# A change to a kernel

A Trainium2 kernel in Tile for eight cores. Each change is traced through the code before it is run; then its result is given, and at the end why.

## The inputs

From the reference program:

~~~python
kernel_name = 'mk_conv_preact_d2_conv_nchw768_32eb48'
~~~

The reference program's inputs, by name, type and shape, before any split over the cores:

~~~text
x: bfloat16 [2, 768, 64, 64]
L0_conv_in_proj_w: bfloat16 [1536, 768]
L0_conv_conv_w: bfloat16 [1536, 1, 3, 3]
L0_conv_conv_b: bfloat16 [1536]
L0_conv_x_proj_w: bfloat16 [56, 1536]
L0_conv_dt_w: bfloat16 [1, 1536, 48]
L0_conv_dt_b: bfloat16 [1, 1536]
L0_conv_A_log: bfloat16 [1, 1536, 4]
L0_conv_D_param: bfloat16 [1, 1536]
L0_conv_ln_g: bfloat16 [1536]
L0_conv_ln_b: bfloat16 [1536]
L0_conv_out_proj_w: bfloat16 [768, 1536]
L1_conv_W_qkv: bfloat16 [768, 768]
L1_conv_W_out: bfloat16 [768, 768]
L1_conv_temp: bfloat16 [12, 1]
~~~

## The kernel

This version passes the check below.

~~~python
import concourse.bass as bass
import concourse.tile as tile
from concourse import mybir
from contextlib import ExitStack
BF = mybir.dt.bfloat16
F32 = mybir.dt.float32
AF = mybir.ActivationFunctionType
ALU = mybir.AluOpType
AX = mybir.AxisListType
ET = mybir.EngineType
G8 = [list(range(8))]
H = 512
HALVES = [[0], [1, 2], [3, 4], [5, 6], [7]]
TU = [len(h) * H for h in HALVES]
NU = len(TU)
BASE = [sum(TU[:k]) for k in range(NU)]
TO = [t // 8 for t in TU]
OFF = [b // 8 for b in BASE]
LA = 2
def input_shard_spec():
    q = ("core_b", "hbm")
    return {
        "L0_conv_in_proj_w": (q, None),
        "L0_conv_conv_w": (q, None, None, None),
        "L0_conv_conv_b": (q,),
        "L0_conv_x_proj_w": (None, q),
        "L0_conv_dt_w": (None, q, None),
        "L0_conv_dt_b": (None, q),
        "L0_conv_A_log": (None, q, None),
        "L0_conv_D_param": (None, q),
    }
def kernel(tc: tile.TileContext, ins: dict, outs: list) -> None:
    with tc.manual_schedule(engines={ET.PE, ET.Activation, ET.DVE, ET.Pool, ET.SP}):
        body(tc, ins, outs)
def body(tc, ins, outs):
    nc = tc.nc
    PE, V, S, P, SY = nc.tensor, nc.vector, nc.scalar, nc.gpsimd, nc.sync
    x = ins["x"].rearrange("b c h w -> b c (h w)")
    out = outs[0].rearrange("b c h w -> b c (h w)")
    def gather(dst, src, repeat, kind="repeat"):
        with tc.collective(replica_groups=G8, shared_outs=[dst], sems=1) as cc:
            (recv,) = cc.sems
            inc = cc.remote_dma_broadcast_einops(dst, src, remote_sem=recv, **{kind: repeat})
            cc.wait_inc(recv, inc, acquire=[dst])
    es = ExitStack()
    cst = es.enter_context(tc.tile_pool(name="cst", bufs=1))
    wrk = es.enter_context(tc.tile_pool(name="wrk", bufs=2))
    drm = es.enter_context(tc.tile_pool(name="drm", bufs=2, space=bass.MemoryType.DRAM))
    pp = es.enter_context(tc.psum_pool(name="pp", bufs=2))
    def psum(tag, shape=(128, H), dtype=F32):
        return pp.tile(list(shape), dtype, name=tag, tag=tag, bufs={"cv": 3, "ms": 1}.get(tag, 2))
    pid_sy = SY.snap(SY.partition_id())
    bsy = SY.snap(pid_sy // 4)
    inw = wrk.tile([128, 3, 768], BF, name="inw", tag="u")
    xt = [wrk.tile([128, 6, H], BF, name="xt0", tag="u"),
          wrk.tile([128, 6, H], BF, name="xt1", tag="yb", bufs=1)]
    xk = x.rearrange("b (k p) l -> b p k l", p=128)
    for h in range(2):
        for b in range(2):
            SY.dma_start(out=xt[b][:, 3 * h:3 * h + 3], in_=xk[b, :, 3 * h:3 * h + 3, bass.ds(pid_sy * H, H)])
    def small(shape, src, name, dtype=BF):
        t = cst.tile(shape, dtype, name=name)
        S.dma_start(out=t[:], in_=src)
        return t
    with nc.allow_non_contiguous_dma("small parameter loads"):
        cw_b = small([128, 3, 9], ins["L0_conv_conv_w"].rearrange("(j p) o a b -> p j (o a b)", p=128), "cw_b")
        cb_b = small([128, 3], ins["L0_conv_conv_b"].rearrange("(j p) -> p j", p=128), "cb_b")
        xpw = small([56, 384], ins["L0_conv_x_proj_w"][:, :], "xpw")
        dtw = small([128, 3, 48], ins["L0_conv_dt_w"].rearrange("o (j p) r -> p (o j) r", p=128), "dtw")
        dtb_b = small([128, 3], ins["L0_conv_dt_b"].rearrange("o (j p) -> p (o j)", p=128), "dtb_b")
        al_b = small([128, 3, 4], ins["L0_conv_A_log"].rearrange("o (j p) n -> p (o j) n", p=128), "al_b")
        dp_b = small([128, 3], ins["L0_conv_D_param"].rearrange("o (j p) -> p (o j)", p=128), "dp_b")
        tp_b = small([128, 12], ins["L1_conv_temp"].rearrange("h o -> (h o)").partition_broadcast(128), "tp_b")
    SY.dma_start(out=inw[:], in_=ins["L0_conv_in_proj_w"].rearrange("(j p) c -> p j c", p=128))
    xc = {}
    def load_x(c):
        xc[c] = wrk.tile([128, 6, H], BF, name="xc")
        SY.dma_start(out=xc[c][:], in_=xk[bass.ds(bsy, 1), :, :, c * H:(c + 1) * H].rearrange("b p k l -> p (b k) l"))
    load_x(0)
    load_x(1)
    pid_v = V.partition_id()
    bv = V.snap(pid_v // 4)
    pid_t = PE.partition_id()
    bt4 = PE.snap((pid_t // 4) * 4)
    ident = cst.tile([128, 128], BF, name="ident")
    identf = cst.tile([128, 128], F32, name="identf")
    for t in (ident, identf):
        P.memset(t[:], 1.0)
        P.affine_select(out=t[:], in_=t[:], compare_op=ALU.is_equal, fill=0.0, base=0,
                        pattern=[[-1, 128]], channel_multiplier=1)
    def band(shape, pattern, cm, width, val, name, dtype=F32, pool=None):
        t = pool[0].tile(shape, dtype, name=name, **pool[1]) if pool else cst.tile(shape, dtype, name=name)
        P.memset(t[:], val)
        P.affine_select(out=t[:], in_=t[:], compare_op=ALU.is_ge, fill=0.0, base=0,
                        pattern=pattern, channel_multiplier=cm)
        P.affine_select(out=t[:], in_=t[:], compare_op=ALU.is_ge, fill=0.0, base=width - 1,
                        pattern=[[-a, n] for a, n in pattern], channel_multiplier=-cm)
        return t
    eg = band([128, 6, 32], [[128, 6], [-24, 32]], 1, 24, 1.0 / 192.0, "eg")
    egt = band([32, 768], [[1, 768]], -24, 24, 1.0, "egt")
    ones_b = cst.tile([128, 1], BF, name="ones_b")
    P.memset(ones_b[:], 1.0)
    nhalf = cst.tile([128, 4], F32, name="nhalf")
    P.memset(nhalf[:], -0.5)
    def group_affine(mva, n, name):
        st = cst.tile([128, 6, n, 2], F32, name=name + "_s")
        V.tensor_reduce(st[:].rearrange("p k b s -> p (k b s)"), mva[:].rearrange("p r f -> p f r"), AX.X, ALU.add)
        g_ps = psum("ms", [32, n, 2])
        for k in range(6):
            PE.matmul(g_ps[:], eg[:, k, :], st[:, k], start=(k == 0), stop=(k == 5))
        g = cst.tile([32, n, 2], F32, name=name + "_g")
        V.tensor_copy(g[:], g_ps[:])
        v = cst.tile([32, n], F32, name=name + "_v")
        V.tensor_tensor(v[:], g[:, :, 0], g[:, :, 0], ALU.mult)
        V.tensor_tensor(v[:], g[:, :, 1], v[:], ALU.subtract)
        V.tensor_scalar(v[:], v[:], 0.0, 1e-5, ALU.max, ALU.add)
        r = cst.tile([32, n, 2], F32, name=name + "_r")
        P.tensor_tensor(r[:, :, 0], v[:], nhalf[0:32, 0:n], ALU.pow)
        V.scalar_tensor_tensor(r[:, :, 1], g[:, :, 0], -1.0, r[:, :, 0], ALU.mult, ALU.mult)
        o_ps = psum("ms", [128, 6, n, 2])
        for k in range(6):
            PE.matmul(o_ps[:, k], egt[:, k * 128:(k + 1) * 128], r[:], start=True, stop=True)
        o = cst.tile([128, 6, n, 2], F32, name=name + "_o")
        V.tensor_copy(o[:], o_ps[:])
        return o
    def square_mean(mv, n):
        tmp = wrk.tile([128, 12], F32, name="mtmp")
        V.tensor_tensor(tmp[:, 0:n], mv[:, :, 0], mv[:, :, 0], ALU.mult)
        V.tensor_tensor(mv[:, :, 1], mv[:, :, 1], tmp[:, 0:n], ALU.add)
    mv = cst.tile([128, 12, 2], F32, name="mv")
    nd = 8
    scr = wrk.tile([128, H], BF, name="scr", tag="db", bufs=3)
    for i in range(nd, 12):
        k, b = divmod(i, 2)
        S.activation(scr[:], xt[b][:, k], AF.Copy, scale=1.0 / H, accum_out=mv[:, i, 0:1])
        S.activation(scr[:], xt[b][:, k], AF.Square, scale=float(H) ** -0.5, accum_out=mv[:, i, 1:2])
    bs = cst.tile([128, 8, 6], F32, name="bs")
    for i in range(nd):
        k, b = divmod(i, 2)
        V.bn_stats(bs[:, i], xt[b][:, k])
        V.bn_aggr(mv[:, i], bs[:, i])
    square_mean(mv[:, 0:nd], nd)
    mva = cst.tile([128, 8, 24], F32, name="mva")
    gather(mva[:], mv[:].rearrange("p k s -> p (k s)"), "R p f -> S p R f")
    inT = wrk.tile([128, 6, 384], BF, name="inT", tag="de")
    for k in range(6):
        tp = psum("ya", [128, 384], BF)
        for j in range(3):
            PE.transpose(tp[:, j * 128:(j + 1) * 128], inw[:, j, k * 128:(k + 1) * 128], ident[:])
        S.copy(inT[:, k], tp[:])
    def to_f32(t, shape, name):
        o = cst.tile(shape, F32, name=name)
        V.tensor_copy(o[:], t[:])
        return o
    cw = to_f32(cw_b, [128, 3, 9], "cw")
    cb = to_f32(cb_b, [128, 3], "cb")
    dtb = to_f32(dtb_b, [128, 3], "dtb")
    dp = to_f32(dp_b, [128, 3], "dp")
    dg = cst.tile([128, 3, 9, 128], BF, name="dg")
    dD = cst.tile([128, 3, 128], BF, name="dD")
    for j in range(3):
        for t in range(9):
            V.tensor_scalar(dg[:, j, t], ident[:], cw[:, j, t:t + 1], None, ALU.mult)
    xpT = cst.tile([128, 3, 56], BF, name="xpT")
    dtT = cst.tile([48, 384], BF, name="dtT")
    tp = psum("ya", [128, 3, 56], BF)
    for j in range(3):
        PE.transpose(tp[:, j], xpw[:, j * 128:(j + 1) * 128], ident[0:56, 0:56])
    S.copy(xpT[:], tp[:])
    tp = psum("ya", [48, 384], BF)
    for j in range(3):
        PE.transpose(tp[:, j * 128:(j + 1) * 128], dtw[:, j], ident[:])
    S.copy(dtT[:], tp[:])
    ga1 = group_affine(mva, 2, "g1")
    own = cst.tile([128, 6, 1, 2], F32, name="own")
    V.tensor_copy(own[:], ga1[:, :, bass.ds(bv, 1), :])
    inS = cst.tile([128, 6, 384], BF, name="inS")
    for k in range(6):
        V.tensor_scalar(inS[:, k], inT[:, k], own[:, k, 0, 0:1], None, ALU.mult)
    tb = cst.tile([128, 6], BF, name="tb")
    V.tensor_copy(tb[:], own[:, :, 0, 1])
    ib = cst.tile([128, 3], F32, name="ib")
    def in_bias():
        ps = psum("ms", [128, 3])
        for j in range(3):
            for k in range(6):
                PE.matmul(ps[:, j:j + 1], inT[:, k, j * 128:(j + 1) * 128], tb[:, k:k + 1], start=(k == 0), stop=(k == 5))
        V.tensor_copy(ib[:], ps[:])
    A = cst.tile([128, 3, 4], F32, name="A")
    xp, u, xd, dgx, de, Bc, xs = {}, {}, {}, {}, {}, {}, {}
    unit_of = {i: (k, n) for k in range(NU) for n, i in enumerate(HALVES[k])}
    def in_proj(i, j):
        if j == 0:
            xp[i] = wrk.tile([128, 3, 10, 66], BF, name="xp")
            P.memset(xp[i][:, :, :, 0:66:65], 0.0)
            if i == 0:
                P.memset(xp[i][:, :, 0, :], 0.0)
            if i == 7:
                P.memset(xp[i][:, :, 9, :], 0.0)
        ps = psum("mm")
        for k in range(6):
            PE.matmul(ps[:], inS[:, k, j * 128:(j + 1) * 128], xc[i][:, k], start=(k == 0), stop=(k == 5))
        if i == 0 and j == 0:
            in_bias()
        S.activation(xp[i][:, j, 1:9, 1:65], ps[:].rearrange("p (a b) -> p a b", b=64),
                     AF.Identity, bias=ib[:, j:j + 1])
        if j == 2:
            if i > 0:
                P.tensor_copy(xp[i - 1][:, :, 9, 1:65], xp[i][:, :, 1, 1:65])
                P.tensor_copy(xp[i][:, :, 0, 1:65], xp[i - 1][:, :, 8, 1:65])
            if i + 2 < 8:
                load_x(i + 2)
    cvp = {}
    def conv(i, j):
        k, s = unit_of[i]
        if j == 0 and s == 0:
            u[k] = wrk.tile([128, 3, TU[k]], BF, name="u")
        ps = cvp[j] = psum("cv")
        for t in range(9):
            dy, dx = divmod(t, 3)
            PE.matmul(ps[:].rearrange("p (a b) -> p a b", b=64), dg[:, j, t],
                      xp[i][:, j, dy:dy + 8, dx:dx + 64], start=(t == 0), stop=(t == 8))
        if j == 2:
            for jj in range(3):
                S.activation(u[k][:, jj, s * H:(s + 1) * H], cvp[jj][:], AF.Silu, bias=cb[:, jj:jj + 1])
    def xproj(i):
        k, s = unit_of[i]
        ps = psum("ms", [56, H])
        for j in range(3):
            PE.matmul(ps[:], xpT[:, j], u[k][:, j, s * H:(s + 1) * H], start=(j == 0), stop=(j == 2))
        xd[i] = wrk.tile([56, H], BF, name="xd")
        S.copy(xd[i][:], ps[:])
        dgx[i] = wrk.tile([56, 8, H], BF, name="dgx", bufs=1)
        gather(dgx[i][:], xd[i][:], "R p f -> S p R f")
    def xsum(i):
        k, s = unit_of[i]
        if s == 0:
            Bc[k] = [wrk.tile([128, TU[k]], BF, name="Bc%d" % n) for n in range(8)]
        xs[i] = wrk.tile([56, H], BF, name="xs")
        ps = psum("ms", [56, H])
        for r in range(4):
            PE.matmul(ps[:], ident[0:56, 0:56], dgx[i][:, bass.ds(bt4 + r, 1), :].rearrange("p o f -> p (o f)"),
                      start=(r == 0), stop=(r == 3))
        S.copy(xs[i][:], ps[:])
        bcd = drm.tile([8, H], BF, name="bcd")
        SY.dma_start(out=bcd[:], in_=xs[i][48:56, :])
        for n in (0, 4, 1, 5, 2, 6, 3, 7):
            SY.dma_start(out=Bc[k][n][:, s * H:(s + 1) * H], in_=bcd[n, :].partition_broadcast(128))
    def dtproj(i):
        k, s = unit_of[i]
        if s == 0:
            de[k] = wrk.tile([128, 3, TU[k]], BF, name="de")
        ps = [psum("cv") for _ in range(3)]
        for j in range(3):
            PE.matmul(ps[j][:], dtT[:, j * 128:(j + 1) * 128], xs[i][0:48, :], start=True, stop=True)
        for j in range(3):
            S.activation(de[k][:, j, s * H:(s + 1) * H], ps[j][:], AF.Softplus, bias=dtb[:, j:j + 1])
    hs = cst.tile([128, 12], F32, name="hs")
    V.memset(hs[:], 0.0)
    steps = [(k, j, n) for k in range(NU) for j in range(3) for n in range(4)]
    NS = len(steps)
    dA, db, hh, gg, dus, ya, yb, yr = {}, {}, {}, {}, {}, {}, {}, {}
    def ahead(s):
        k, j, n = steps[s]
        t = TU[k]
        if n == 0:
            dus[j] = wrk.tile([128, t], BF, name="du")
            V.tensor_tensor(dus[j][:], de[k][:, j], u[k][:, j], ALU.mult)
        dA[s] = wrk.tile([128, t], F32, name="dA", bufs=3)
        S.activation(dA[s][:], de[k][:, j], AF.Exp, scale=A[:, j, n:n + 1])
        db[s] = wrk.tile([128, t], BF, name="db", bufs=3)
        P.tensor_tensor(db[s][:], dus[j][:], Bc[k][n][:], ALU.mult)
    def scan(s):
        k, j, n = steps[s]
        hh[s] = wrk.tile([128, TU[k]], BF, name="hh", bufs=3)
        V.tensor_tensor_scan(hh[s][:], dA[s][:], db[s][:], hs[:, 4 * j + n:4 * j + n + 1], ALU.mult, ALU.add)
    def cmul(s):
        k, j, n = steps[s]
        t = TU[k]
        gg[s] = wrk.tile([128, t], BF, name="g", bufs=3)
        V.tensor_tensor(gg[s][:], hh[s][:], Bc[k][4 + n][:], ALU.mult)
        P.tensor_copy(hs[:, 4 * j + n:4 * j + n + 1], hh[s][:, t - 1:t])
    def yacc(s):
        k, j, n = steps[s]
        hv = range(TU[k] // H)
        if n == 0:
            if j == 0:
                yb[k] = wrk.tile([128, 8, 3, TO[k]], BF, name="yb", bufs=1)
            ya[j] = [psum("ya") for _ in hv]
            for h in hv:
                PE.matmul(ya[j][h][:], dD[:, j], u[k][:, j, h * H:(h + 1) * H], start=True, stop=False)
        for h in hv:
            PE.matmul(ya[j][h][:], ident[:], gg[s][:, h * H:(h + 1) * H], start=False, stop=(n == 3))
        if n == 3:
            r = H // TO[k]
            for h in hv:
                S.copy(yb[k][:, r * h:r * h + r, j, :], ya[j][h][:].rearrange("p (s t) -> p s t", t=TO[k]))
            if j == 2:
                yr[k] = wrk.tile([128, 8, 3, TO[k]], BF, name="yr", bufs=1)
                gather(yr[k][:], yb[k][:], "R p S c f -> S p R c f", "rearrange")
    xr = cst.tile([128, 6, 2, 512], BF, name="xr")
    owT = cst.tile([128, 12, 768], BF, name="owT")
    wb = cst.tile([128, 6], F32, name="wb")
    stg = {}
    def ow_load():
        gb = wrk.tile([128, 2, 1536], BF, name="gbc", tag="yr", bufs=1)
        stg["g"], stg["b"] = gb[:, 0], gb[:, 1]
        SY.dma_start(out=stg["g"], in_=ins["L0_conv_ln_g"][:].partition_broadcast(128))
        SY.dma_start(out=stg["b"], in_=ins["L0_conv_ln_b"][:].partition_broadcast(128))
    def ow_nat(m):
        stg[m] = wrk.tile([128, 1536], BF, name="nat", tag="dA", bufs=3)
        SY.dma_start(out=stg[m][:], in_=ins["L0_conv_out_proj_w"][m * 128:(m + 1) * 128, :])
    def ow_prep(m):
        nat = stg[m]
        pr = wrk.tile([128, 1536], BF, name="owp", tag="sq", bufs=1)
        P.tensor_tensor(pr[:], nat[:], stg["b"], ALU.mult)
        S.activation(pr[:], pr[:], AF.Copy, accum_out=wb[:, m:m + 1])
        sm = wrk.tile([128, 1], F32, name="owm")
        V.scalar_tensor_tensor(nat[:], nat[:], 1.0, stg["g"], ALU.mult, ALU.mult, accum_out=sm[:])
        V.tensor_scalar(sm[:], sm[:], -1.0 / 1536.0, None, ALU.mult)
        V.tensor_scalar(nat[:], nat[:], sm[:], None, ALU.add)
        for a, b in ((0, 8), (8, 12)):
            tp = psum("ya", [128, b - a, 128], BF)
            for k in range(a, b):
                PE.transpose(tp[:, k - a], nat[:, k * 128:(k + 1) * 128], ident[:])
            S.copy(owT[:, a:b, m * 128:(m + 1) * 128], tp[:])
    def xr_load(k):
        for b in range(2):
            SY.dma_start(out=xr[:, :, b, OFF[k]:OFF[k] + TO[k]], in_=xk[b, :, :, bass.ds(pid_sy * TO[k] + BASE[k], TO[k])])
    bs2 = cst.tile([128, 6, 2, NU, 6], F32, name="bs2")
    op = {}
    def op_sq(k, part):
        if part == 0:
            op["sq"] = wrk.tile([128, 8, 3, TO[k]], BF, name="sq", bufs=1)
        a, b = 2 * part, 2 * part + 2
        P.tensor_tensor(op["sq"][:, a:b], yr[k][:, a:b], yr[k][:, a:b], ALU.mult)
    def yview(t, b, d, n):
        return t.rearrange("p (b q) j t -> p b q j t", b=2)[:, b, d // 3, d % 3, :]
    def op_stats(k):
        n = TO[k]
        ps = psum("ms", [128, 2, 2])
        for b in range(2):
            for s, src in ((0, yr[k]), (1, op["sq"])):
                for d in range(12):
                    PE.matmul(ps[0:n, b, s:s + 1], yview(src[:], b, d, n), ones_b[:], start=(d == 0), stop=(d == 11))
        sm = wrk.tile([128, 2, 2], F32, name="sm")
        V.tensor_scalar(sm[0:n], ps[0:n], 1.0 / 1536.0, None, ALU.mult)
        vv = wrk.tile([128, 2], F32, name="vv")
        V.tensor_tensor(vv[0:n], sm[0:n, :, 0], sm[0:n, :, 0], ALU.mult)
        V.tensor_tensor(vv[0:n], sm[0:n, :, 1], vv[0:n], ALU.subtract)
        V.tensor_scalar(vv[0:n], vv[0:n], 0.0, 1e-5, ALU.max, ALU.add)
        op["rs"] = wrk.tile([128, 2], F32, name="rs")
        P.tensor_tensor(op["rs"][0:n], vv[0:n], nhalf[0:n, 0:2], ALU.pow)
    def op_bcast(k):
        n = TO[k]
        ps = psum("ms", [128, 2, n])
        for b in range(2):
            rt = wrk.tile([128, 128], F32, name="rt")
            V.tensor_scalar(rt[0:n], identf[0:n], 0.0, op["rs"][0:n, b:b + 1], ALU.mult, ALU.add)
            PE.matmul(ps[:, b], rt[0:n], identf[0:n, 0:n], start=True, stop=True)
        op["rb"] = wrk.tile([128, 1, 2, n], F32, name="rb", bufs=1)
        V.tensor_copy(op["rb"][:, 0], ps[:])
    def op_mm(k, m2):
        n = TO[k]
        y = yr[k][:].rearrange("p (b q) j t -> p b q j t", b=2)
        ps = psum("mm", [128, 2, 2, n])
        for mi in range(2):
            m = 2 * m2 + mi
            for d in range(12):
                PE.matmul(ps[:, mi], owT[:, d, m * 128:(m + 1) * 128], y[:, :, d // 3, d % 3, :],
                          start=(d == 0), stop=(d == 11))
        z = wrk.tile([128, 2, 2, n], BF, name="z")
        V.tensor_tensor(z[:], ps[:], op["rb"][:].broadcast_to([128, 2, 2, n]), ALU.mult)
        for mi in range(2):
            m = 2 * m2 + mi
            xs_ = xr[:, m, :, OFF[k]:OFF[k] + n]
            V.scalar_tensor_tensor(xs_, z[:, mi], wb[:, m:m + 1], xs_, ALU.add, ALU.add)
            for b in range(2):
                V.bn_stats(bs2[:, m, b, k], xr[:, m, b, OFF[k]:OFF[k] + n])
    late = {}
    def late_weights(name, m):
        if m == 0:
            tags = {"L1_conv_W_qkv": ("xc", "xc"), "L1_conv_W_out": ("u", "de")}[name]
            late[name] = [wrk.tile([128, 3, 768], BF, name=name + str(h), tag=tags[h]) for h in range(2)]
        nat = wrk.tile([128, 768], BF, name="nat2", tag="xp")
        SY.dma_start(out=nat[:], in_=ins[name][m * 128:(m + 1) * 128, :])
        tp = psum("mm", [128, 6, 128], BF)
        for k in range(6):
            PE.transpose(tp[:, k], nat[:, k * 128:(k + 1) * 128], ident[:])
        for h in range(2):
            S.copy(late[name][h][:, :, m * 128:(m + 1) * 128], tp[:, 3 * h:3 * h + 3])
    def lw(name, k, m):
        return late[name][k // 3][:, k % 3, m * 128:(m + 1) * 128]
    W1, W2 = "L1_conv_W_qkv", "L1_conv_W_out"
    S.activation(A[:], al_b[:], AF.Exp)
    V.tensor_scalar(A[:], A[:], -1.0, None, ALU.mult)
    for j in range(3):
        in_proj(0, j)
    ow_load()
    for m in range(3):
        ow_nat(m)
    for j in range(3):
        in_proj(1, j)
    for j in range(3):
        conv(0, j)
    for j in range(3):
        V.tensor_scalar(dD[:, j], ident[:], dp[:, j:j + 1], None, ALU.mult)
    xproj(0)
    for m in range(3):
        ow_prep(m)
        ow_nat(m + 3)
    xsum(0)
    dtproj(0)
    for m in range(3, 6):
        ow_prep(m)
    def IP(i, *js):
        return [lambda j=j: in_proj(i, j) for j in js]
    def CV(i, *js):
        return [lambda j=j: conv(i, j) for j in js]
    def F(fn, *a):
        return [lambda: fn(*a)]
    plan = {}
    def at(k, j, n, fns):
        plan.setdefault((k, 4 * j + n), []).extend(fns)
    for k in range(NU - 1):
        nxt = HALVES[k + 1]
        a = nxt[0]
        if a < 7:
            at(k, 0, 0, IP(a + 1, 0, 1))
            at(k, 0, 1, IP(a + 1, 2) + CV(a, 0))
            at(k, 0, 2, CV(a, 1, 2))
            at(k, 0, 3, F(xproj, a))
        else:
            at(k, 0, 0, CV(a, 0))
            at(k, 0, 1, CV(a, 1))
            at(k, 0, 2, CV(a, 2) + F(xproj, a))
        if len(nxt) == 2:
            b = nxt[1]
            if b < 7:
                at(k, 0, 3, IP(b + 1, 0))
                at(k, 1, 0, IP(b + 1, 1, 2))
            at(k, 1, 0, CV(b, 0))
            at(k, 1, 1, CV(b, 1, 2))
            at(k, 1, 2, F(xproj, b))
            at(k, 1, 2, F(xsum, a))
            at(k, 2, 0, F(xsum, b))
            at(k, 2, 1, F(dtproj, a) + F(dtproj, b))
        else:
            at(k, 1, 1, F(xsum, a))
            at(k, 1, 2, F(dtproj, a))
    for k in range(1, NU):
        o = k - 1
        for p_ in range(4):
            at(k, 1, p_ - 1 if p_ else 0, F(op_sq, o, p_))
        at(k, 1, 3, F(op_stats, o))
        at(k, 2, 0, F(op_bcast, o))
        at(k, 2, 1, F(op_mm, o, 0))
        at(k, 2, 2, F(op_mm, o, 1))
        at(k, 2, 3, F(op_mm, o, 2))
    for k in range(NU):
        at(min(k + 1, 3), 0, 0 if k < 4 else 1, F(xr_load, k))
    for m in range(6):
        at(4, 0, m // 2, F(late_weights, W1, m))
        at(4, 1, m // 2, F(late_weights, W2, m))
    for s in range(LA):
        ahead(s)
    for s in range(NS + 2):
        if s < NS:
            k, j, n = steps[s]
            if s + LA < NS and steps[s + LA][0] == k:
                ahead(s + LA)
            scan(s)
        if 0 <= s - 1 < NS:
            cmul(s - 1)
        if s < NS:
            for fn in plan.get((k, 4 * j + n), ()):
                fn()
            if s + LA < NS and steps[s + LA][0] != k:
                ahead(s + LA)
        if 0 <= s - 2:
            yacc(s - 2)
    o = NU - 1
    for p_ in range(4):
        op_sq(o, p_)
    op_stats(o)
    op_bcast(o)
    for m2 in range(3):
        op_mm(o, m2)
    hsel = band([12, 768], [[1, 768]], -64, 64, 1.0, "hsel", pool=(wrk, dict(tag="u")))
    hselb = cst.tile([12, 768], BF, name="hselb")
    P.tensor_copy(hselb[:], hsel[:])
    hmask = band([128, 6, 12], [[128, 6], [-64, 12]], 1, 64, 1.0, "hmask")
    mv2 = cst.tile([128, 12, 2], F32, name="mv2")
    for k in range(6):
        for b in range(2):
            V.bn_aggr(mv2[:, 2 * k + b], bs2[:, k, b].rearrange("p c s -> p (c s)"))
    square_mean(mv2[:], 12)
    mva2 = cst.tile([128, 8, 24], F32, name="mva2")
    gather(mva2[:], mv2[:].rearrange("p k s -> p (k s)"), "R p f -> S p R f")
    ga2 = group_affine(mva2, 2, "g2")
    def trio(b, name, tags):
        t = [wrk.tile([128, 2, H], BF, name="%s%d%d" % (name, b, i), tag=tags[i],
                      **({"bufs": 3} if tags[i] in ("g", "hh", "db") else {})) for i in range(3)]
        return [t[k // 2][:, k % 2] for k in range(6)]
    def single(b, name, tag):
        t = wrk.tile([128, 6, H], BF, name="%s%d" % (name, b), tag=tag, bufs=1)
        return [t[:, k] for k in range(6)]
    B = [dict(), dict()]
    for b in range(2):
        B[b]["x1"] = [xr[:, k, b] for k in range(6)]
    B[0].update(xn=single(0, "xn", "yr"), w=single(0, "w", "yb"), w2=single(0, "w2", "sq"), wp=trio(0, "wp", ("Bc0", "Bc1", "Bc2")))
    B[1].update(xn=single(1, "xn", "dgx"), w=trio(1, "w", ("Bc3", "Bc4", "Bc5")), w2=trio(1, "w2", ("Bc6", "Bc7", "hh")),
                wp=trio(1, "wp", ("g", "g", "g")))
    def sb_norm(b):
        for k in range(6):
            V.tensor_scalar(B[b]["xn"][k], B[b]["x1"][k], ga2[:, k, b, 0:1], ga2[:, k, b, 1:2], ALU.mult, ALU.add)
        B[b]["nsq"] = cst.tile([128, 6], F32, name="nsq%d" % b)
    def sb_qkv(b, m):
        ps = psum("mm")
        for k in range(6):
            PE.matmul(ps[:], lw(W1, k, m), B[b]["xn"][k], start=(k == 0), stop=(k == 5))
        S.activation(B[b]["w2"][m], ps[:], AF.Square, accum_out=B[b]["nsq"][:, m:m + 1])
        V.tensor_copy(B[b]["w"][m], ps[:])
    def sb_norms_exchange(b):
        B[b]["nsa"] = cst.tile([128, 8, 6], F32, name="nsa%d" % b)
        gather(B[b]["nsa"][:], B[b]["nsq"][:], "R p f -> S p R f")
    def sb_pi(b):
        inv = wrk.tile([128, 6], F32, name="inv")
        V.tensor_reduce(inv[:], B[b]["nsa"][:].rearrange("p r f -> p f r"), AX.X, ALU.add)
        V.tensor_scalar(inv[:], inv[:], 1e-24, None, ALU.max)
        V.reciprocal(inv[:], inv[:])
        sel = wrk.tile([128, 6, 12], BF, name="sel")
        for k in range(6):
            V.scalar_tensor_tensor(sel[:, k], hmask[:, k], inv[:, k:k + 1], tp_b[:], ALU.mult, ALU.mult)
        lgt = psum("ms", [128, 4, 12])
        for t in range(4):
            for k in range(6):
                PE.matmul(lgt[:, t], B[b]["w2"][k][:, t * 128:(t + 1) * 128], sel[:, k], start=(k == 0), stop=(k == 5))
        mx = wrk.tile([128, 4], F32, name="mx")
        V.tensor_reduce(mx[:], lgt[:], AX.X, ALU.max)
        e = wrk.tile([128, 4, 12], F32, name="e")
        V.tensor_tensor(e[:], lgt[:], mx[:].unsqueeze(2).broadcast_to([128, 4, 12]), ALU.subtract)
        S.activation(e[:], e[:], AF.Exp)
        sx = wrk.tile([128, 4], F32, name="sx")
        V.tensor_reduce(sx[:], e[:], AX.X, ALU.add)
        V.reciprocal(sx[:], sx[:])
        pit = wrk.tile([128, 4, 12], BF, name="pit")
        V.tensor_tensor(pit[:], e[:], sx[:].unsqueeze(2).broadcast_to([128, 4, 12]), ALU.mult)
        tp = psum("ms", [12, 4, 128], BF)
        for t in range(4):
            PE.transpose(tp[:, t], pit[:, t], ident[:])
        pi = wrk.tile([12, H], BF, name="pi")
        pis = wrk.tile([12, 1], F32, name="pis")
        S.activation(pi[:], tp[:].rearrange("h a b -> h (a b)"), AF.Copy, accum_out=pis[:])
        B[b]["pi"], B[b]["pis"] = pi, pis
    def sb_dots(b):
        dots = cst.tile([128, 12], F32, name="dots%d" % b)
        ps = psum("ms", [128, 6])
        for k in range(6):
            PE.matmul(ps[:, k:k + 1], hsel[:, k * 128:(k + 1) * 128], B[b]["pis"][:], start=True, stop=True)
        V.tensor_copy(dots[:, 6:12], ps[:])
        for k in range(6):
            ps = psum("ya")
            PE.matmul(ps[:], hselb[:, k * 128:(k + 1) * 128], B[b]["pi"][:], start=True, stop=True)
            V.tensor_tensor(B[b]["wp"][k], ps[:], B[b]["w"][k], ALU.mult)
            sc = wrk.tile([128, H], BF, name="sc", tag="du")
            V.scalar_tensor_tensor(sc[:], B[b]["wp"][k], 1.0, B[b]["w"][k], ALU.mult, ALU.mult, accum_out=dots[:, k:k + 1])
        B[b]["dta"] = cst.tile([128, 8, 12], F32, name="dta%d" % b)
        gather(B[b]["dta"][:], dots[:], "R p f -> S p R f")
    def sb_attn(b):
        ds = wrk.tile([128, 12], F32, name="ds")
        V.tensor_reduce(ds[:], B[b]["dta"][:].rearrange("p r f -> p f r"), AX.X, ALU.add)
        V.tensor_scalar(ds[:, 6:12], ds[:, 6:12], 1e-8, None, ALU.add)
        V.reciprocal(ds[:, 6:12], ds[:, 6:12])
        V.tensor_tensor(ds[:, 0:6], ds[:, 0:6], ds[:, 6:12], ALU.mult)
        V.tensor_scalar(ds[:, 0:6], ds[:, 0:6], 1.0, -1.0, ALU.add, ALU.mult)
        V.reciprocal(ds[:, 0:6], ds[:, 0:6])
        for k in range(6):
            V.tensor_scalar(B[b]["wp"][k], B[b]["wp"][k], ds[:, k:k + 1], None, ALU.mult)
    def sb_out(b, m):
        ps = psum("mm")
        for k in range(6):
            PE.matmul(ps[:], lw(W2, k, m), B[b]["wp"][k], start=(k == 0), stop=(k == 5))
        ob = wrk.tile([128, H], BF, name="ob", tag="db", bufs=3)
        V.tensor_tensor(ob[:], ps[:], B[b]["x1"][m], ALU.add)
        ogs = [wrk.tile([128, 1536], BF, name="og0", tag="dA", bufs=3),
               wrk.tile([128, 1024], BF, name="og1", tag="xp"),
               wrk.tile([128, 1536], BF, name="og2", tag="dA", bufs=3)]
        where = [(0, 0), (0, 512), (1, 0), (2, 0), (2, 1024)]
        with tc.collective(replica_groups=G8, shared_outs=[o[:] for o in ogs], sems=1) as cc:
            (recv,) = cc.sems
            inc = 0
            for k in range(NU):
                g, o = where[k]
                dst = ogs[g][:, o:o + TU[k]].rearrange("p (r t) -> p r t", r=8)
                inc += cc.remote_dma_broadcast_einops(dst, ob[:, OFF[k]:OFF[k] + TO[k]], remote_sem=recv, repeat="R p t -> S p R t")
            cc.wait_inc(recv, inc, acquire=[o[:] for o in ogs])
        for og, lo, n in ((ogs[0], 0, 1536), (ogs[1], 1536, 1024), (ogs[2], 2560, 1536)):
            SY.dma_start(out=out[b, m * 128:(m + 1) * 128, lo:lo + n], in_=og[:])
    sb_norm(0)
    for m in range(6):
        sb_qkv(0, m)
    sb_norms_exchange(0)
    sb_norm(1)
    for m in range(3):
        sb_qkv(1, m)
    sb_pi(0)
    sb_dots(0)
    for m in range(3, 6):
        sb_qkv(1, m)
    sb_norms_exchange(1)
    sb_attn(0)
    for m in range(3):
        sb_out(0, m)
    sb_pi(1)
    for m in range(3, 5):
        sb_out(0, m)
    sb_dots(1)
    sb_out(0, 5)
    sb_attn(1)
    for m in range(6):
        sb_out(1, m)
    es.close()
~~~

## The check

Each version is built for the chip and then run in the instruction-level simulator with its race detector on. The run must end, and the outputs must be finite and agree with the reference within bounds. A version can fail by a data race, a semaphore race, a deadlock, NaN or inf, wrong values, a read of memory that it has not written, or a refusal by the build. The simulator fills memory that was never written with NaN and refuses most reads of bytes that still belong to an earlier tile. Tile gives a tile its slot at its first write; tiles of one tag take their slots in the order in which the code first writes them, while other ready work may be reordered; a deadlock over slots is found when the kernel is built.

## Change 1, to the kernel above

~~~diff
--- before.py
+++ after.py
@@ -76,8 +76,21 @@
     def load_x(c):
         xc[c] = wrk.tile([128, 6, H], BF, name="xc")
         SY.dma_start(out=xc[c][:], in_=xk[bass.ds(bsy, 1), :, :, c * H:(c + 1) * H].rearrange("b p k l -> p (b k) l"))
+    stg = {}
+    def ow_nat(m):
+        stg[m] = wrk.tile([128, 1536], BF, name="nat", tag=("dA", "dA", "dA", "de", "nat", "nat")[m],
+                          bufs=(3, 3, 3, 2, 1, 1)[m])
+        SY.dma_start(out=stg[m][:], in_=ins["L0_conv_out_proj_w"][m * 128:(m + 1) * 128, :])
+    gb = wrk.tile([128, 2, 1536], BF, name="gbc", tag="yr", bufs=1)
+    stg["g"], stg["b"] = gb[:, 0], gb[:, 1]
+    SY.dma_start(out=stg["g"], in_=ins["L0_conv_ln_g"][:].partition_broadcast(128))
+    SY.dma_start(out=stg["b"], in_=ins["L0_conv_ln_b"][:].partition_broadcast(128))
     load_x(0)
+    for m in range(2):
+        ow_nat(m)
     load_x(1)
+    for m in range(2, 5):
+        ow_nat(m)
     pid_v = V.partition_id()
     bv = V.snap(pid_v // 4)
     pid_t = PE.partition_id()
@@ -171,6 +184,25 @@
     for j in range(3):
         PE.transpose(tp[:, j * 128:(j + 1) * 128], dtw[:, j], ident[:])
     S.copy(dtT[:], tp[:])
+    owT = cst.tile([128, 12, 768], BF, name="owT")
+    wb = cst.tile([128, 6], F32, name="wb")
+    def ow_prep(m):
+        nat = stg[m]
+        pr = wrk.tile([128, 1536], BF, name="owp", tag="sq", bufs=1)
+        P.tensor_tensor(pr[:], nat[:], stg["b"], ALU.mult)
+        sm = wrk.tile([128, 1], F32, name="owm")
+        V.scalar_tensor_tensor(nat[:], nat[:], 1.0, stg["g"], ALU.mult, ALU.mult, accum_out=sm[:])
+        V.tensor_scalar(sm[:], sm[:], -1.0 / 1536.0, None, ALU.mult)
+        V.tensor_scalar(nat[:], nat[:], sm[:], None, ALU.add)
+        stg["p"] = pr
+    def ow_sum(m):
+        S.activation(stg["p"][:], stg["p"][:], AF.Copy, accum_out=wb[:, m:m + 1])
+    def ow_tr(m):
+        for a, b in ((0, 8), (8, 12)):
+            tp = psum("cv", [128, b - a, 128], BF)
+            for k in range(a, b):
+                PE.transpose(tp[:, k - a], stg[m][:, k * 128:(k + 1) * 128], ident[:])
+            S.copy(owT[:, a:b, m * 128:(m + 1) * 128], tp[:])
     ga1 = group_affine(mva, 2, "g1")
     own = cst.tile([128, 6, 1, 2], F32, name="own")
     V.tensor_copy(own[:], ga1[:, :, bass.ds(bv, 1), :])
@@ -189,63 +221,82 @@
     A = cst.tile([128, 3, 4], F32, name="A")
     xp, u, xd, dgx, de, Bc, xs = {}, {}, {}, {}, {}, {}, {}
     unit_of = {i: (k, n) for k in range(NU) for n, i in enumerate(HALVES[k])}
+    def xp_new(i):
+        xp[i] = wrk.tile([128, 3, 10, 66], BF, name="xp")
+        P.memset(xp[i][:, :, :, 0:66:65], 0.0)
+        if i == 0:
+            P.memset(xp[i][:, :, 0, :], 0.0)
+        if i == 7:
+            P.memset(xp[i][:, :, 9, :], 0.0)
     def in_proj(i, j):
         if j == 0:
-            xp[i] = wrk.tile([128, 3, 10, 66], BF, name="xp")
-            P.memset(xp[i][:, :, :, 0:66:65], 0.0)
-            if i == 0:
-                P.memset(xp[i][:, :, 0, :], 0.0)
-            if i == 7:
-                P.memset(xp[i][:, :, 9, :], 0.0)
+            xp_new(i)
         ps = psum("mm")
         for k in range(6):
             PE.matmul(ps[:], inS[:, k, j * 128:(j + 1) * 128], xc[i][:, k], start=(k == 0), stop=(k == 5))
-        if i == 0 and j == 0:
-            in_bias()
-        S.activation(xp[i][:, j, 1:9, 1:65], ps[:].rearrange("p (a b) -> p a b", b=64),
-                     AF.Identity, bias=ib[:, j:j + 1])
-        if j == 2:
-            if i > 0:
-                P.tensor_copy(xp[i - 1][:, :, 9, 1:65], xp[i][:, :, 1, 1:65])
+        if j == 2 and i + 2 < 8:
+            load_x(i + 2)
+        def evac():
+            S.activation(xp[i][:, j, 1:9, 1:65], ps[:].rearrange("p (a b) -> p a b", b=64),
+                         AF.Identity, bias=ib[:, j:j + 1])
+            if j == 2 and i > 0:
+                if i > 1:
+                    P.tensor_copy(xp[i - 1][:, :, 9, 1:65], xp[i][:, :, 1, 1:65])
                 P.tensor_copy(xp[i][:, :, 0, 1:65], xp[i - 1][:, :, 8, 1:65])
-            if i + 2 < 8:
-                load_x(i + 2)
-    cvp = {}
+        return evac
+    def in_proj_row():
+        ps = psum("ms", [128, 3, 64])
+        for j in range(3):
+            for k in range(6):
+                PE.matmul(ps[:, j], inS[:, k, j * 128:(j + 1) * 128], xc[1][:, k, 0:64], start=(k == 0), stop=(k == 5))
+        for j in range(3):
+            S.activation(xp[0][:, j, 9, 1:65], ps[:, j], AF.Identity, bias=ib[:, j:j + 1])
     def conv(i, j):
         k, s = unit_of[i]
         if j == 0 and s == 0:
             u[k] = wrk.tile([128, 3, TU[k]], BF, name="u")
-        ps = cvp[j] = psum("cv")
+        ps = psum("cv")
         for t in range(9):
             dy, dx = divmod(t, 3)
             PE.matmul(ps[:].rearrange("p (a b) -> p a b", b=64), dg[:, j, t],
                       xp[i][:, j, dy:dy + 8, dx:dx + 64], start=(t == 0), stop=(t == 8))
-        if j == 2:
-            for jj in range(3):
-                S.activation(u[k][:, jj, s * H:(s + 1) * H], cvp[jj][:], AF.Silu, bias=cb[:, jj:jj + 1])
+        def evac():
+            S.activation(u[k][:, j, s * H:(s + 1) * H], ps[:], AF.Silu, bias=cb[:, j:j + 1])
+        return evac
     def xproj(i):
         k, s = unit_of[i]
         ps = psum("ms", [56, H])
         for j in range(3):
             PE.matmul(ps[:], xpT[:, j], u[k][:, j, s * H:(s + 1) * H], start=(j == 0), stop=(j == 2))
-        xd[i] = wrk.tile([56, H], BF, name="xd")
-        S.copy(xd[i][:], ps[:])
-        dgx[i] = wrk.tile([56, 8, H], BF, name="dgx", bufs=1)
-        gather(dgx[i][:], xd[i][:], "R p f -> S p R f")
+        def evac():
+            xd[i] = wrk.tile([56, H], BF, name="xd")
+            S.copy(xd[i][:], ps[:])
+            dgx[i] = wrk.tile([56, 8, H], BF, name="dgx", bufs=1)
+            gather(dgx[i][:], xd[i][:], "R p f -> S p R f")
+        return evac
     def xsum(i):
         k, s = unit_of[i]
         if s == 0:
             Bc[k] = [wrk.tile([128, TU[k]], BF, name="Bc%d" % n) for n in range(8)]
-        xs[i] = wrk.tile([56, H], BF, name="xs")
         ps = psum("ms", [56, H])
         for r in range(4):
             PE.matmul(ps[:], ident[0:56, 0:56], dgx[i][:, bass.ds(bt4 + r, 1), :].rearrange("p o f -> p (o f)"),
                       start=(r == 0), stop=(r == 3))
-        S.copy(xs[i][:], ps[:])
-        bcd = drm.tile([8, H], BF, name="bcd")
-        SY.dma_start(out=bcd[:], in_=xs[i][48:56, :])
+        def evac():
+            xs[i] = wrk.tile([56, H], BF, name="xs")
+            S.copy(xs[i][:], ps[:])
+            if i == 0:
+                return
+            bcd = drm.tile([8, H], BF, name="bcd")
+            SY.dma_start(out=bcd[:], in_=xs[i][48:56, :])
+            for n in (0, 4, 1, 5, 2, 6, 3, 7):
+                SY.dma_start(out=Bc[k][n][:, s * H:(s + 1) * H], in_=bcd[n, :].partition_broadcast(128))
+        return evac
+    def rows0():
         for n in (0, 4, 1, 5, 2, 6, 3, 7):
-            SY.dma_start(out=Bc[k][n][:, s * H:(s + 1) * H], in_=bcd[n, :].partition_broadcast(128))
+            ps = psum("mm")
+            PE.matmul(ps[:], ident[0:56, 48 + n:49 + n].broadcast_to([56, 128]), xs[0][:], start=True, stop=True)
+            V.tensor_copy(Bc[0][n][:], ps[:])
     def dtproj(i):
         k, s = unit_of[i]
         if s == 0:
@@ -253,8 +304,10 @@
         ps = [psum("cv") for _ in range(3)]
         for j in range(3):
             PE.matmul(ps[j][:], dtT[:, j * 128:(j + 1) * 128], xs[i][0:48, :], start=True, stop=True)
-        for j in range(3):
-            S.activation(de[k][:, j, s * H:(s + 1) * H], ps[j][:], AF.Softplus, bias=dtb[:, j:j + 1])
+        def evac():
+            for j in range(3):
+                S.activation(de[k][:, j, s * H:(s + 1) * H], ps[j][:], AF.Softplus, bias=dtb[:, j:j + 1])
+        return evac
     hs = cst.tile([128, 12], F32, name="hs")
     V.memset(hs[:], 0.0)
     steps = [(k, j, n) for k in range(NU) for j in range(3) for n in range(4)]
@@ -299,31 +352,6 @@
                 yr[k] = wrk.tile([128, 8, 3, TO[k]], BF, name="yr", bufs=1)
                 gather(yr[k][:], yb[k][:], "R p S c f -> S p R c f", "rearrange")
     xr = cst.tile([128, 6, 2, 512], BF, name="xr")
-    owT = cst.tile([128, 12, 768], BF, name="owT")
-    wb = cst.tile([128, 6], F32, name="wb")
-    stg = {}
-    def ow_load():
-        gb = wrk.tile([128, 2, 1536], BF, name="gbc", tag="yr", bufs=1)
-        stg["g"], stg["b"] = gb[:, 0], gb[:, 1]
-        SY.dma_start(out=stg["g"], in_=ins["L0_conv_ln_g"][:].partition_broadcast(128))
-        SY.dma_start(out=stg["b"], in_=ins["L0_conv_ln_b"][:].partition_broadcast(128))
-    def ow_nat(m):
-        stg[m] = wrk.tile([128, 1536], BF, name="nat", tag="dA", bufs=3)
-        SY.dma_start(out=stg[m][:], in_=ins["L0_conv_out_proj_w"][m * 128:(m + 1) * 128, :])
-    def ow_prep(m):
-        nat = stg[m]
-        pr = wrk.tile([128, 1536], BF, name="owp", tag="sq", bufs=1)
-        P.tensor_tensor(pr[:], nat[:], stg["b"], ALU.mult)
-        S.activation(pr[:], pr[:], AF.Copy, accum_out=wb[:, m:m + 1])
-        sm = wrk.tile([128, 1], F32, name="owm")
-        V.scalar_tensor_tensor(nat[:], nat[:], 1.0, stg["g"], ALU.mult, ALU.mult, accum_out=sm[:])
-        V.tensor_scalar(sm[:], sm[:], -1.0 / 1536.0, None, ALU.mult)
-        V.tensor_scalar(nat[:], nat[:], sm[:], None, ALU.add)
-        for a, b in ((0, 8), (8, 12)):
-            tp = psum("ya", [128, b - a, 128], BF)
-            for k in range(a, b):
-                PE.transpose(tp[:, k - a], nat[:, k * 128:(k + 1) * 128], ident[:])
-            S.copy(owT[:, a:b, m * 128:(m + 1) * 128], tp[:])
     def xr_load(k):
         for b in range(2):
             SY.dma_start(out=xr[:, :, b, OFF[k]:OFF[k] + TO[k]], in_=xk[b, :, :, bass.ds(pid_sy * TO[k] + BASE[k], TO[k])])
@@ -343,14 +371,16 @@
             for s, src in ((0, yr[k]), (1, op["sq"])):
                 for d in range(12):
                     PE.matmul(ps[0:n, b, s:s + 1], yview(src[:], b, d, n), ones_b[:], start=(d == 0), stop=(d == 11))
-        sm = wrk.tile([128, 2, 2], F32, name="sm")
-        V.tensor_scalar(sm[0:n], ps[0:n], 1.0 / 1536.0, None, ALU.mult)
-        vv = wrk.tile([128, 2], F32, name="vv")
-        V.tensor_tensor(vv[0:n], sm[0:n, :, 0], sm[0:n, :, 0], ALU.mult)
-        V.tensor_tensor(vv[0:n], sm[0:n, :, 1], vv[0:n], ALU.subtract)
-        V.tensor_scalar(vv[0:n], vv[0:n], 0.0, 1e-5, ALU.max, ALU.add)
-        op["rs"] = wrk.tile([128, 2], F32, name="rs")
-        P.tensor_tensor(op["rs"][0:n], vv[0:n], nhalf[0:n, 0:2], ALU.pow)
+        def rest():
+            sm = wrk.tile([128, 2, 2], F32, name="sm")
+            V.tensor_scalar(sm[0:n], ps[0:n], 1.0 / 1536.0, None, ALU.mult)
+            vv = wrk.tile([128, 2], F32, name="vv")
+            V.tensor_tensor(vv[0:n], sm[0:n, :, 0], sm[0:n, :, 0], ALU.mult)
+            V.tensor_tensor(vv[0:n], sm[0:n, :, 1], vv[0:n], ALU.subtract)
+            V.tensor_scalar(vv[0:n], vv[0:n], 0.0, 1e-5, ALU.max, ALU.add)
+            op["rs"] = wrk.tile([128, 2], F32, name="rs")
+            P.tensor_tensor(op["rs"][0:n], vv[0:n], nhalf[0:n, 0:2], ALU.pow)
+        return rest
     def op_bcast(k):
         n = TO[k]
         ps = psum("ms", [128, 2, n])
@@ -358,8 +388,10 @@
             rt = wrk.tile([128, 128], F32, name="rt")
             V.tensor_scalar(rt[0:n], identf[0:n], 0.0, op["rs"][0:n, b:b + 1], ALU.mult, ALU.add)
             PE.matmul(ps[:, b], rt[0:n], identf[0:n, 0:n], start=True, stop=True)
-        op["rb"] = wrk.tile([128, 1, 2, n], F32, name="rb", bufs=1)
-        V.tensor_copy(op["rb"][:, 0], ps[:])
+        def rest():
+            op["rb"] = wrk.tile([128, 1, 2, n], F32, name="rb", bufs=1)
+            V.tensor_copy(op["rb"][:, 0], ps[:])
+        return rest
     def op_mm(k, m2):
         n = TO[k]
         y = yr[k][:].rearrange("p (b q) j t -> p b q j t", b=2)
@@ -369,50 +401,58 @@
             for d in range(12):
                 PE.matmul(ps[:, mi], owT[:, d, m * 128:(m + 1) * 128], y[:, :, d // 3, d % 3, :],
                           start=(d == 0), stop=(d == 11))
-        z = wrk.tile([128, 2, 2, n], BF, name="z")
-        V.tensor_tensor(z[:], ps[:], op["rb"][:].broadcast_to([128, 2, 2, n]), ALU.mult)
-        for mi in range(2):
-            m = 2 * m2 + mi
-            xs_ = xr[:, m, :, OFF[k]:OFF[k] + n]
-            V.scalar_tensor_tensor(xs_, z[:, mi], wb[:, m:m + 1], xs_, ALU.add, ALU.add)
-            for b in range(2):
-                V.bn_stats(bs2[:, m, b, k], xr[:, m, b, OFF[k]:OFF[k] + n])
+        def rest():
+            z = wrk.tile([128, 2, 2, n], BF, name="z")
+            V.tensor_tensor(z[:], ps[:], op["rb"][:].broadcast_to([128, 2, 2, n]), ALU.mult)
+            for mi in range(2):
+                m = 2 * m2 + mi
+                xs_ = xr[:, m, :, OFF[k]:OFF[k] + n]
+                V.scalar_tensor_tensor(xs_, z[:, mi], wb[:, m:m + 1], xs_, ALU.add, ALU.add)
+                for b in range(2):
+                    V.bn_stats(bs2[:, m, b, k], xr[:, m, b, OFF[k]:OFF[k] + n])
+        return rest
     late = {}
     def late_weights(name, m):
         if m == 0:
             tags = {"L1_conv_W_qkv": ("xc", "xc"), "L1_conv_W_out": ("u", "de")}[name]
             late[name] = [wrk.tile([128, 3, 768], BF, name=name + str(h), tag=tags[h]) for h in range(2)]
-        nat = wrk.tile([128, 768], BF, name="nat2", tag="xp")
+        nat = wrk.tile([128, 768], BF, name="nat2", tag="nat", bufs=1)
         SY.dma_start(out=nat[:], in_=ins[name][m * 128:(m + 1) * 128, :])
         tp = psum("mm", [128, 6, 128], BF)
         for k in range(6):
             PE.transpose(tp[:, k], nat[:, k * 128:(k + 1) * 128], ident[:])
-        for h in range(2):
-            S.copy(late[name][h][:, :, m * 128:(m + 1) * 128], tp[:, 3 * h:3 * h + 3])
+        def evac():
+            for h in range(2):
+                S.copy(late[name][h][:, :, m * 128:(m + 1) * 128], tp[:, 3 * h:3 * h + 3])
+        return evac
     def lw(name, k, m):
         return late[name][k // 3][:, k % 3, m * 128:(m + 1) * 128]
     W1, W2 = "L1_conv_W_qkv", "L1_conv_W_out"
     S.activation(A[:], al_b[:], AF.Exp)
+    xp_fill = [in_proj(0, 0)]
+    in_bias()
     V.tensor_scalar(A[:], A[:], -1.0, None, ALU.mult)
-    for j in range(3):
-        in_proj(0, j)
-    ow_load()
-    for m in range(3):
-        ow_nat(m)
-    for j in range(3):
-        in_proj(1, j)
-    for j in range(3):
-        conv(0, j)
+    xp_fill.append(in_proj(0, 1))
+    for f in xp_fill:
+        f()
+    in_proj(0, 2)()
+    in_proj_row()
+    cv = [conv(0, j) for j in range(3)]
+    for f in cv:
+        f()
     for j in range(3):
         V.tensor_scalar(dD[:, j], ident[:], dp[:, j:j + 1], None, ALU.mult)
-    xproj(0)
-    for m in range(3):
+    xproj(0)()
+    for m in range(5):
         ow_prep(m)
-        ow_nat(m + 3)
-    xsum(0)
-    dtproj(0)
-    for m in range(3, 6):
-        ow_prep(m)
+        ow_sum(m)
+        if m < 3:
+            in_proj(1, m)()
+            ow_tr(m)
+    xsum(0)()
+    f = dtproj(0)
+    f()
+    rows0()
     def IP(i, *js):
         return [lambda j=j: in_proj(i, j) for j in js]
     def CV(i, *js):
@@ -426,66 +466,85 @@
         nxt = HALVES[k + 1]
         a = nxt[0]
         if a < 7:
-            at(k, 0, 0, IP(a + 1, 0, 1))
-            at(k, 0, 1, IP(a + 1, 2) + CV(a, 0))
+            at(k, 0, 0, IP(a + 1, 0))
+            at(k, 0, 1, IP(a + 1, 1, 2) + CV(a, 0))
             at(k, 0, 2, CV(a, 1, 2))
             at(k, 0, 3, F(xproj, a))
         else:
             at(k, 0, 0, CV(a, 0))
-            at(k, 0, 1, CV(a, 1))
-            at(k, 0, 2, CV(a, 2) + F(xproj, a))
+            at(k, 0, 1, CV(a, 1, 2))
+            at(k, 0, 2, F(xproj, a))
         if len(nxt) == 2:
             b = nxt[1]
             if b < 7:
                 at(k, 0, 3, IP(b + 1, 0))
                 at(k, 1, 0, IP(b + 1, 1, 2))
-            at(k, 1, 0, CV(b, 0))
-            at(k, 1, 1, CV(b, 1, 2))
-            at(k, 1, 2, F(xproj, b))
-            at(k, 1, 2, F(xsum, a))
-            at(k, 2, 0, F(xsum, b))
-            at(k, 2, 1, F(dtproj, a) + F(dtproj, b))
+            at(k, 1, 1, CV(b, 0, 1))
+            at(k, 1, 2, F(xsum, a) + CV(b, 2))
+            at(k, 1, 3, F(xproj, b))
+            at(k, 2, 0, F(dtproj, a))
+            at(k, 2, 1, F(xsum, b))
+            at(k, 2, 2, F(dtproj, b))
         else:
             at(k, 1, 1, F(xsum, a))
-            at(k, 1, 2, F(dtproj, a))
+            at(k, 1, 3, F(dtproj, a))
+    at(0, 1, 0, F(ow_tr, 3))
+    at(0, 1, 2, F(ow_tr, 4) + F(ow_nat, 5))
+    at(0, 2, 2, F(ow_prep, 5) + F(ow_sum, 5))
+    at(0, 2, 3, F(ow_tr, 5))
     for k in range(1, NU):
         o = k - 1
         for p_ in range(4):
-            at(k, 1, p_ - 1 if p_ else 0, F(op_sq, o, p_))
+            at(k, 1, p_ // 2, F(op_sq, o, p_))
         at(k, 1, 3, F(op_stats, o))
-        at(k, 2, 0, F(op_bcast, o))
-        at(k, 2, 1, F(op_mm, o, 0))
-        at(k, 2, 2, F(op_mm, o, 1))
-        at(k, 2, 3, F(op_mm, o, 2))
+        at(k, 2, 1, F(op_bcast, o))
+        at(k, 2, 2, F(op_mm, o, 0))
+        at(k, 2, 3, F(op_mm, o, 1))
+        at(k + 1, 0, 0, F(op_mm, o, 2))
     for k in range(NU):
         at(min(k + 1, 3), 0, 0 if k < 4 else 1, F(xr_load, k))
     for m in range(6):
-        at(4, 0, m // 2, F(late_weights, W1, m))
+        at(4, 0, 2 + m // 3, F(late_weights, W1, m))
         at(4, 1, m // 2, F(late_weights, W2, m))
     for s in range(LA):
         ahead(s)
+    deferred = []
+    def run(fns):
+        for fn in fns:
+            d = fn()
+            if d:
+                deferred.append(d)
+    def flush():
+        for d in deferred:
+            d()
+        deferred.clear()
     for s in range(NS + 2):
         if s < NS:
             k, j, n = steps[s]
-            if s + LA < NS and steps[s + LA][0] == k:
+            if s + LA < NS:
                 ahead(s + LA)
+            flush()
             scan(s)
         if 0 <= s - 1 < NS:
             cmul(s - 1)
         if s < NS:
-            for fn in plan.get((k, 4 * j + n), ()):
-                fn()
-            if s + LA < NS and steps[s + LA][0] != k:
-                ahead(s + LA)
+            run(plan.get((k, 4 * j + n), ()))
+        elif s == NS:
+            flush()
+            run(plan.get((NU, 0), ()))
         if 0 <= s - 2:
             yacc(s - 2)
+    flush()
     o = NU - 1
     for p_ in range(4):
         op_sq(o, p_)
-    op_stats(o)
-    op_bcast(o)
-    for m2 in range(3):
-        op_mm(o, m2)
+    op_stats(o)()
+    op_bcast(o)()
+    r = [op_mm(o, 0), op_mm(o, 1)]
+    r[0]()
+    r.append(op_mm(o, 2))
+    r[1]()
+    r[2]()
     hsel = band([12, 768], [[1, 768]], -64, 64, 1.0, "hsel", pool=(wrk, dict(tag="u")))
     hselb = cst.tile([12, 768], BF, name="hselb")
     P.tensor_copy(hselb[:], hsel[:])
~~~

### Trace

1. The diff, hunk by hunk.
 - `ow_nat` and the `gbc` load move up. Tags of `nat`: dA ×3, de, nat.
 - `ow_prep` is split into prep, `ow_sum` and `ow_tr`; `ow_tr` uses PSUM tag `cv`.
 - `in_proj`, `conv`, `xproj`, `xsum` and `dtproj` issue their PE work and return an `evac`. `in_proj_row` fills row 9 of `xp[0]`. `rows0` builds `Bc[0]` on PE and V.
 - `op_stats`, `op_bcast`, `op_mm` and `late_weights` also return deferred closures. `nat2` moves to tag `nat`.
 - The prologue is reordered, the plan is shifted, and the main loop gains `deferred`, `run` and `flush`. `ahead(s + LA)` is now always called at the head of a step, before `flush()`.

2. Early loads. In tag `de` (bufs 2), `nat` m=3 is written first and `inT` second; `de[0]` follows. `inT` is last read in `in_bias`, and `nat` 3 is last read by `ow_tr(3)` at step 4. `de[1]` is first written at step 9, so both slots come free in time. In `dA` (bufs 3), `nat` 0..2 are consumed by `ow_tr(0..2)` before `ahead(0)`. Tag `nat` (bufs 1): `ow_tr(4)` precedes `ow_nat(5)` in the same entry. No cycle appears.

3. New operands. `rows0` multiplies a [56, 128] zero-step broadcast of column 48+n of `ident` by `xs[0]` of [56, 512]. Output partition m receives row 48+n of `xs[0]`, which is B or C for n. The output is 512 fp32, or 2 KiB, one bank, as the Trainium skill's PSUM page requires. `V.tensor_copy` empties it into `Bc[0][n]`; GpSimd touches no PSUM here. It closes.

4. Row 9 of `xp[0]`. `in_proj_row` reads `xc[1][:, k, 0:64]`, the first image row of chunk 1, and S writes `xp[0][:, j, 9, 1:65]` with bias. It precedes `conv(0, j)`. For i=1 the copy into `xp[0]` row 9 is skipped by `if i > 1`, while row 0 of `xp[1]` is still copied from `xp[0]` row 8. Chunk 0 is whole.

5. PSUM tag `ms` (1 buffer) with deferred release: at (k,1,3), k = 1 and 2, `xproj(b)` and `op_stats(o)` are both issued on PE before either evacuation. Can PE block for ever? The second matmul waits for `S.copy(xd[i][:], ps[:])`, which is traced in the next step's flush. Ahead of it on S is only an Exp whose `dA` slot was freed by an earlier `scan`; nothing there waits for the blocked PE work. Tag `mm` (2 buffers) with three `late_weights` at (4,0,2) has the same shape: S frees the first tile without help from PE. No deadlock.

6. Deferred evacuation against the convolutions. Who writes row 9 of `xp[a]`, and when? The writer is `P.tensor_copy(xp[i - 1][:, :, 9, 1:65], xp[i][:, :, 1, 1:65])`, inside `evac` of `in_proj(a+1, 2)`.
 - First trip: k=0, a=1. `at(0, 0, 1, IP(2, 1, 2) + CV(1, 0))` runs at s=1. `run` calls `in_proj(2,1)` and `in_proj(2,2)` and appends their evacs to `deferred`, then calls `conv(1, 0)` at once.
 - `conv(1, 0)` issues nine matmuls on `xp[i][:, j, dy:dy + 8, dx:dx + 64]`. With dy=2 that covers rows 2..9 of `xp[1]`.
 - `flush()` runs only at the head of s=2. Thus row 9, columns 1..64, of `xp[1]` has no writer in front of these matmuls; `xp_new(1)` set only columns 0 and 65.
 - In the old code `in_proj(2, 2)` did the copy inside the call, before `conv(1, 0)`. The new order removed that, and a dependency cannot point to a write that comes later in the program.

7. Does a middle trip differ? k=1, a=3: `IP(4, 1, 2) + CV(3, 0)` again share step (1,0,1), and row 9 of `xp[3]` is read before its copy; its slot held `xp[1]` before. For b, the last IP entries stand at (k,1,0) and the first convolutions at (k,1,1), with a flush between, so b is sound. The last unit, a=7, has row 9 from the memset in `xp_new(7)`, also sound.

8. The hoisted `ahead`. At s = 12k+10, step (k,2,2), `ahead(12k+12)` is for (k+1,0,0). For k=0, t = TU[1] = 1024, and `V.tensor_tensor(dus[j][:], de[k][:, j], u[k][:, j], ALU.mult)` reads `de[1][:, 0]`, all 1024 columns.
 - `dtproj(1)` runs at s=8 and its evac at s=9: columns 0..511 exist.
 - `dtproj(2)` runs at s=10, after this `ahead`, and its evac is flushed at s=11. Columns 512..1023 are unwritten at the read.
 - `xsum(2)` runs at s=9 and its evac comes in the flush at s=10, which stands after `ahead`; the second half of `Bc[1][0]` is likewise missing when P multiplies.
 - The slot of `de[1]` earlier held `nat` 3 or `inT`. Columns 512..1023 of j=0 are bytes 1024..2047, inside either old tile (3072 or 4608 bytes), so the bytes still belong to an earlier tile.
 - For k=3 the next unit has one chunk; `dtproj(7)` at (3,1,3) is flushed at (3,2,0), in time.

9. Remaining places. `ow_tr(4)` at (0,1,2) takes two `cv` buffers beside the one held by `conv(2, 2)`: three in all. `op_mm(o, 2)` moves to (k+1,0,0) and reads `yr[o+1-1]`, one unit late. `yr` has bufs=1, and the next unit's gather is issued by `yacc` of (k,2,3), at s = 12k+13, after that read at s = 12k+12. Sound.

10. Weighing. Two faults hold on every schedule, because program order itself places the read ahead of the write: row 9 of `xp[1]` at s=1, then the second half of `de[1]` and `Bc[1]` at s=10. The first bytes are memory nobody has written in the second `xp` slot; the second are bytes of an earlier tile, which the simulator refuses outright. Both are reads before any write, and that is the forecast.

Verdict before the run: it reads memory that it has not written, or goes out of bounds (chance of passing: 3 in 100).

### Result

The version deadlocked.

~~~text
concourse.bass_interp.DeadlockException: Deadlock detected!
Tile ms_1403 (needed by I-1406, InstMatmult from kernel.py::390) is waiting for a slot of tag 'ms' (without tag= or offset=, a tile's tag is its name) of pool 'pp' (bufs=1); all of that tag's slots are held by ms_1398.
If the tiles on a line above must be live at the same time, raise bufs= for their tag or give some of them another tag.
Core 0, ins I-1409, InstMatmult from kernel.py::390 deadlocked waiting for instruction I-1406, InstMatmult from kernel.py::390 to start in instruction I-1409
Core 0, ins I-1410, InstMatmult from kernel.py::346 deadlocked waiting for instruction I-1409, InstMatmult from kernel.py::390 to start in instruction I-1410
Core 0, ins I-1411, InstMatmult from kernel.py::346 deadlocked waiting for instruction I-1410, InstMatmult from kernel.py::346 to start in instruction I-1411
Core 0, ins I-1412, InstTensorCopy from kernel.py::350 deadlocked waiting for instruction I-1410, InstMatmult from kernel.py::346 to complete in instruction I-1412
Core 0, ins I-1413, InstTensorCopy from kernel.py::350 deadlocked waiting for instruction I-1411, InstMatmult from kernel.py::346 to complete in instruction I-1413
Core 0, ins I-1413, InstTensorCopy from kernel.py::350 deadlocked waiting for instruction I-1412, InstTensorCopy from kernel.py::350 to start in instruction I-1413
Core 0, ins I-1417, InstActivation from kernel.py::323 deadlocked waiting for instruction I-1413, InstTensorCopy from kernel.py::350 to start in instruction I-1417
Core 0, ins I-1421, InstTensorCopy from kernel.py::287 deadlocked waiting for instruction I-1417, InstActivation from kernel.py::323 to start in instruction I-1421
Core 0, ins I-1423, InstDMACopy from kernel.py::291 deadlocked waiting for instruction I-1421, InstTensorCopy from kernel.py::287 to complete in instruction I-1423
Core 0, ins I-1424, InstDMACopy from kernel.py::293 deadlocked waiting for instruction I-142
~~~

## Trying a fix

The message: `op_bcast`'s matmul I-1406 (line 390) needs the one `ms` buffer, held by ms_1398. PE queues the `yacc` matmuls (346) behind it; their `S.copy` (350, I-1413) blocks the Exp (323) and then `xsum`'s deferred copy (287, I-1421), which would free ms_1398. The last printed line is cut. In step (k,2,1) the change puts `xsum(b)` and `op_bcast(o)` together, and `yacc(s - 2)` there has n == 3. Step 5 checked only (k,1,3), where `yacc` emits no copy. The broadcast needs a step with `ms` free: at (k,2,0) the flush has emptied `op_stats`. Deferral and the hoisted `ahead` also break the reads of steps 6 and 8: row 9 needs its flush before `conv(a, 0)`, and a next-unit `ahead` needs the flushed `dtproj(b)`.

~~~diff
--- before.py
+++ after.py
@@ -468,6 +468,6 @@
         if a < 7:
             at(k, 0, 0, IP(a + 1, 0))
-            at(k, 0, 1, IP(a + 1, 1, 2) + CV(a, 0))
-            at(k, 0, 2, CV(a, 1, 2))
+            at(k, 0, 1, IP(a + 1, 1, 2))
+            at(k, 0, 2, CV(a, 0, 1, 2))
             at(k, 0, 3, F(xproj, a))
         else:
@@ -498,5 +498,5 @@
             at(k, 1, p_ // 2, F(op_sq, o, p_))
         at(k, 1, 3, F(op_stats, o))
-        at(k, 2, 1, F(op_bcast, o))
+        at(k, 2, 0, F(op_bcast, o))
         at(k, 2, 2, F(op_mm, o, 0))
         at(k, 2, 3, F(op_mm, o, 1))
@@ -522,5 +522,5 @@
         if s < NS:
             k, j, n = steps[s]
-            if s + LA < NS:
+            if s + LA < NS and steps[s + LA][0] == k:
                 ahead(s + LA)
             flush()
@@ -530,4 +530,7 @@
         if s < NS:
             run(plan.get((k, 4 * j + n), ()))
+            if s + LA < NS and steps[s + LA][0] != k:
+                flush()
+                ahead(s + LA)
         elif s == NS:
             flush()
~~~

No step with an n == 3 `yacc` now asks for more buffers of a PSUM tag than it has. Three convolutions at (k,0,2) fill exactly the three `cv` buffers, all flushed before. `op["rs"]` exists at (k,2,0), and `op["rb"]` before `op_mm`. Both halves of `de` and `Bc` precede the next unit's `ahead`. The remaining risk is a fault elsewhere in the large change, such as early slots or `rows0`, hidden so far by the deadlock. Chance of passing: 80 in 100.

The patched version passed the check.

The run confirms that the patched version builds and agrees with the reference; it was not run on a chip. No hunk was tested alone. The patch cures the fault, giving up the same-step `conv(a, 0)` and the hoisted next-unit `ahead`. Its flush at (k,2,3), and both at k=3, order more than needed. "Step 5 checked only (k,1,3)" holds for `ms` alone; it also checked `mm` at (4,0,2). Both pairings remain.

## Why change 1 failed

The rule comes from the message: `ms` has one slot, and a tile waiting for it deadlocks if the release depends on work queued behind the waiting instruction. Before the change two `ms` users also shared a step, (k, 2, 0), but `xsum` issued its `S.copy` inside the call, ahead of the `yacc` copies on S.

The second rule is that a read needs its write earlier in the program. The old `in_proj` copied row 9 inside the call, and the old loop called the next unit's `ahead` after the plan's entries.

On a chip. The build stops while the instructions are being ordered, so no program exists and nothing reaches a chip.

The trace in hindsight. Step 5 failed. It tested one `ms` pair, `xproj(b)` with `op_stats(o)`, where `yacc` handles n = 1 and puts no copy on S. It did not list the other steps with two `ms` users; the plan lines for (k, 2, 1) and `yacc(s - 2)` with `if n == 3` were printed.

Step 10 ranked the late writes first, though a slot deadlock stops the build before any read is simulated.

Steps 6 and 8 read the order correctly: row 9 of `xp[a]` and the second halves of `de[1]` and `Bc[1]` are read before their writes. No run showed these faults, since the deadlock came first. In the patched version `CV(a, 0, 1, 2)` follows a flush, and the next unit's `ahead` follows the plan's entries and a flush.

Step 10 also calls the `Bc[1]` bytes an earlier tile's; the only earlier tile of that tag, `Bc[0][0]`, has 512 columns, so columns 512..1023 were never written in either slot.

To carry over. When a PSUM evacuation is deferred past other work, list every step in which more tiles of one tag meet than the tag has slots, and follow the evacuating engine's queue up to the deferred copy for anything that waits on later PE work, such as the lagged `yacc` copies here. Then check that each reader of the evacuated data still comes after the flush.
